# A change to a kernel

A Trainium2 kernel in Tile. Each change is traced through the code before it is run; then its result is given, and at the end why.

## The reference

~~~python
import numpy as np
import jax
import jax.numpy as jnp
def _softmax(x, axis=-1):
    return jax.nn.softmax(x, axis=axis)
def _gelu(x):
    return jax.nn.gelu(x, approximate=True)
def _silu(x):
    return jax.nn.silu(x)
def _sigmoid(x):
    return jax.nn.sigmoid(x)
def _layernorm(x, axis=-1, eps=1e-05):
    m = jnp.mean(x, axis=axis, keepdims=True)
    v = jnp.var(x, axis=axis, keepdims=True)
    return (x - m) / jnp.sqrt(v + eps)
def _scatter_add(tgt, idx, src, axis=0):
    return tgt.at[idx].add(src)
def _segment_sum(src, seg, n):
    return jax.ops.segment_sum(src, seg, n)
kernel_name = 'mk_adaln_d1_jaxref_r4_bd6188'
def setup_inputs(seed: int=0):
    np.random.seed(seed)
    _w = jnp.asarray
    def _L0_attn_setup():
        import jax, jax.numpy as jnp
        import numpy as np
        D_MODEL = 256
        N_HEADS = 16
        SEQ_LEN = 512
        BATCH = 4
        D_HEAD = D_MODEL // N_HEADS
        key = jax.random.key(seed)
        ks = jax.random.split(key, 5)
        s = 1.0 / np.sqrt(D_MODEL)
        x = jax.random.normal(ks[0], (BATCH, SEQ_LEN, D_MODEL), dtype=jnp.float32)
        W_qkv = jax.random.uniform(ks[1], (3 * D_MODEL, D_MODEL), jnp.float32, -s, s)
        b_qkv = jax.random.uniform(ks[2], (3 * D_MODEL,), jnp.float32, -s, s)
        W_o = jax.random.uniform(ks[3], (D_MODEL, D_MODEL), jnp.float32, -s, s)
        b_o = jax.random.uniform(ks[4], (D_MODEL,), jnp.float32, -s, s)
        return {'x': x, 'W_qkv': W_qkv, 'b_qkv': b_qkv, 'W_o': W_o, 'b_o': b_o}
    _L0_attn_in = _L0_attn_setup()
    def _L0_ffn_setup():
        import jax, jax.numpy as jnp
        import numpy as np
        D_MODEL, D_FF, N_EXPERTS, TOP_K = (256, 512, 8, 2)
        B, S = (2, 512)
        key = jax.random.key(seed)
        k1, k2, k3, k4 = jax.random.split(key, 4)
        scale = 0.02
        return {'x': jax.random.normal(k1, (B, S, D_MODEL), dtype=jnp.float32), 'gate_w': jax.random.normal(k2, (D_MODEL, N_EXPERTS), dtype=jnp.float32) * scale, 'w1': jax.random.normal(k3, (N_EXPERTS, D_MODEL, D_FF), dtype=jnp.float32) * scale, 'w2': jax.random.normal(k4, (N_EXPERTS, D_FF, D_MODEL), dtype=jnp.float32) * scale}
    _L0_ffn_in = _L0_ffn_setup()
    _L0_c = _w((lambda *s: np.random.randn(*s).astype(np.float32) * 0.05)(4, 256))
    _L0_wmod = _w((lambda *s: np.random.randn(*s).astype(np.float32) * 0.05)(256, 6 * 256) * 256 ** (-0.5))
    _d = {'L0_attn_x': _L0_attn_in['x'], 'L0_attn_W_qkv': _L0_attn_in['W_qkv'], 'L0_attn_b_qkv': _L0_attn_in['b_qkv'], 'L0_attn_W_o': _L0_attn_in['W_o'], 'L0_attn_b_o': _L0_attn_in['b_o'], 'L0_ffn_gate_w': _L0_ffn_in['gate_w'], 'L0_ffn_w1': _L0_ffn_in['w1'], 'L0_ffn_w2': _L0_ffn_in['w2'], 'L0_c': _L0_c, 'L0_wmod': _L0_wmod}
    _x0 = _d['L0_attn_x']
    _d['L0_attn_x'] = jax.random.normal(jax.random.fold_in(jax.random.key(seed), 1), (4, 1024, 256), dtype=_x0.dtype)
    del _x0
    return _d
def reference(L0_attn_x, L0_attn_W_qkv, L0_attn_b_qkv, L0_attn_W_o, L0_attn_b_o, L0_ffn_gate_w, L0_ffn_w1, L0_ffn_w2, L0_c, L0_wmod):
    def _L0_attn_ref(x, W_qkv, b_qkv, W_o, b_o):
        import jax, jax.numpy as jnp
        import numpy as np
        D_MODEL = 256
        N_HEADS = 16
        SEQ_LEN = 512
        BATCH = 4
        D_HEAD = D_MODEL // N_HEADS
        b, t, d = x.shape
        qkv = x @ W_qkv.T + b_qkv
        qkv = qkv.reshape(b, t, 3, N_HEADS, D_HEAD)
        Q, K, V = jnp.moveaxis(qkv, 2, 0)
        Q = Q.transpose(0, 2, 1, 3)
        K = K.transpose(0, 2, 1, 3)
        V = V.transpose(0, 2, 1, 3)
        scores = jnp.einsum('bhqd,bhkd->bhqk', Q, K) / np.sqrt(D_HEAD)
        causal = jnp.triu(jnp.full((t, t), -jnp.inf, dtype=scores.dtype), k=1)
        attn = jax.nn.softmax(scores + causal, axis=-1)
        O = jnp.einsum('bhqk,bhkd->bhqd', attn, V)
        O = O.transpose(0, 2, 1, 3).reshape(b, t, d)
        return O @ W_o.T + b_o
    def _L0_ffn_ref(x, gate_w, w1, w2):
        import jax, jax.numpy as jnp
        import numpy as np
        D_MODEL, D_FF, N_EXPERTS, TOP_K = (256, 512, 8, 2)
        B, S = (2, 512)
        router_logits = jnp.einsum('bsd,de->bse', x, gate_w)
        top_logits, top_idx = jax.lax.top_k(router_logits, TOP_K)
        top_w = jax.nn.softmax(top_logits, axis=-1)
        combine = jnp.sum(jax.nn.one_hot(top_idx, N_EXPERTS, dtype=x.dtype) * top_w[..., None], axis=-2)
        h = jax.nn.silu(jnp.einsum('bsd,edf->ebsf', x, w1))
        y = jnp.einsum('ebsf,efd->ebsd', h, w2)
        out = jnp.einsum('ebsd,bse->bsd', y, combine)
        return out
    x = L0_attn_x
    mod = (_silu(L0_c) @ L0_wmod).reshape(L0_c.shape[0], 6, 1, -1)
    sa, ca, ga, sb, cb, gb = (mod[:, 0], mod[:, 1], mod[:, 2], mod[:, 3], mod[:, 4], mod[:, 5])
    ga = (2 * (ga >= 0) - 1) * jnp.maximum(jnp.abs(ga), 0.25)
    gb = (2 * (gb >= 0) - 1) * jnp.maximum(jnp.abs(gb), 0.25)
    h = _layernorm(x, axis=-1) * (1 + ca) + sa
    x = x + ga * _L0_attn_ref(h, L0_attn_W_qkv, L0_attn_b_qkv, L0_attn_W_o, L0_attn_b_o)
    h = _layernorm(x, axis=-1) * (1 + cb) + sb
    x = x + gb * _L0_ffn_ref(h, L0_ffn_gate_w, L0_ffn_w1, L0_ffn_w2)
    return x
_drawn_inputs = setup_inputs
def setup_inputs(seed=0):
    import zlib
    import numpy as np
    out = dict(_drawn_inputs(seed))
    spreads = {}
    factors = {'L0_attn_W_qkv': 7.467,
     'L0_attn_b_qkv': 8.0,
     'L0_attn_W_o': 5.903,
     'L0_attn_b_o': 21.513,
     'L0_ffn_gate_w': 4.912,
     'L0_ffn_w1': 4.274,
     'L0_ffn_w2': 4.233,
     'L0_c': 3.062,
     'L0_wmod': 3.011}
    for name, (base, spread) in spreads.items():
        noise = np.random.default_rng([zlib.crc32(name.encode()), seed]).standard_normal(out[name].shape)
        drawn = base * np.exp(spread * noise) if base else spread * noise
        out[name] = jnp.asarray(drawn.astype(out[name].dtype))
    for name, factor in factors.items():
        out[name] = (out[name] * factor).astype(out[name].dtype)
    return out
~~~

## The kernel

This version passes the check below. Parts that the changes do not touch are left out, as marked.

~~~python
from collections import deque
from contextlib import ExitStack
import concourse.bass as bass
import concourse.tile as tile
from concourse import mybir
from concourse.masks import make_identity
from concourse._compat import with_exitstack
F32 = mybir.dt.float32
I32 = mybir.dt.int32
BF16 = mybir.dt.bfloat16
AF = mybir.ActivationFunctionType
ALU = mybir.AluOpType
AX = mybir.AxisListType
PSUM = bass.MemoryType.PSUM
DRAM = bass.MemoryType.DRAM
P = 128
D = 256
NDC = D // P
H = 16
DH = D // H
HW = 32
NQD = H * HW // P
E = 8
FF = 512
NFC = FF // P
BLK = 256
RW = D + 3
EPS = 1e-5
MASKED = -(2.0**127)
SCALE = 1.0 / DH**0.5
def layer_norm_pieces(nc, pool, x_b, eps, tag):
# ... lines 32 to 34 left out
    def stats(t):
        st = pool.tile([P, 6], F32, tag=f"st{tag}", name=f"st{tag}")
# ... lines 37 to 60 left out
    nc.scalar.activation(out, ps, AF.Identity, bias=bias, scale=scale)
# ... lines 62 to 79 left out
):
    nc = tc.nc
    B, T, _ = x.shape
    NT = T // P
    NH = T // 512
    NTOK = B * T
# ... lines 86 to 88 left out
    NB = NFULL + NHALF
    EARLY = -(-(2 * (NTOK - T) - E * (BLK - 1)) // BLK)
    ROWS = NTOK + BLK
    JUNK = E * ROWS
    const = ctx.enter_context(tc.tile_pool(name="const", bufs=1))
    xpool = ctx.enter_context(tc.tile_pool(name="xpool", bufs=1))
    dram = ctx.enter_context(tc.tile_pool(name="dram", bufs=1, space=DRAM))
    slots = dram.tile([JUNK + BLK, RW], F32, name="slots")
    blank = dram.tile([BLK, RW], F32, name="blank")
    mods = dram.tile([B, 4, D], F32, name="mods")
    def ctile(shape, name, dtype=F32):
        return const.tile(shape, dtype, tag=name, name=name)
    xs = [xpool.tile([P, NT, D], F32, tag=f"x{b}", name=f"x{b}") for b in range(B)]
    x_view = x.rearrange("b (t p) d -> b p t d", p=P)
# ... lines 103 to 110 left out
    for j in range(4):
        nc.gpsimd.affine_select(
            out=extra, in_=extra, compare_op=ALU.not_equal, fill=-1.0, base=-HW * j - DH,
            pattern=[[0, 1]], channel_multiplier=1,
# ... lines 115 to 117 left out
    nc.gpsimd.affine_select(
        out=cmask[:, 512 - P : 512], in_=cmask[:, 512 - P : 512], compare_op=ALU.is_ge, fill=MASKED,
        base=0, pattern=[[-1, P]], channel_multiplier=1,
    )
    qmask, unit = ctile([P, P], "qmask", BF16), ctile([P, P], "unit", BF16)
    nc.gpsimd.tensor_copy(qmask, cmask[:, 512 - P : 512])
    nc.gpsimd.tensor_copy(unit, ident)
    lower, upto = ctile([P, E, E], "lower"), ctile([P, E, E], "upto")
    for mask, op in ((lower, ALU.is_gt), (upto, ALU.is_ge)):
        nc.gpsimd.memset(mask, 1.0)
        nc.gpsimd.affine_select(
            out=mask, in_=mask, compare_op=op, fill=0.0, base=0,
            pattern=[[1, E], [-1, E]], channel_multiplier=0,
        )
    before, ones = ctile([P, P], "before"), ctile([P, P], "ones")
    nc.gpsimd.memset(ones, 1.0)
    nc.gpsimd.memset(before, 1.0)
    nc.gpsimd.affine_select(
        out=before, in_=before, compare_op=ALU.is_gt, fill=0.0, base=0,
        pattern=[[1, P]], channel_multiplier=-1,
    )
    def counted(pattern, name, base=0, channel=0):
        shape = [P, *(n for _, n in pattern)]
        i = ctile(shape, name + "_i", I32)
        nc.gpsimd.iota(i, pattern=pattern, base=base, channel_multiplier=channel)
        f = ctile(shape, name)
        nc.gpsimd.tensor_copy(f, i)
        return i, f
    token = counted([[T, B], [P, NT]], "token", 0, 1)[0]
    batch = counted([[1, B], [0, NT]], "batch")[1]
    batches = counted([[0, BLK // P], [1, B]], "batches")[1]
    ebase = counted([[ROWS, E]], "ebase")[1]
    steps = counted([[BLK, NTOK // BLK]], "steps")[1]
    sizes = EARLY, NFULL - EARLY, NHALF
    blocks = counted([[1, max(sizes)]], "blocks")[1]
    tables = [ctile([P, 2, n], f"table{i}", I32) for i, n in enumerate(sizes)]
    blank_at = ctile([P, E], "blank_at", I32)
    taken, taken2 = ctile([P, E + 1], "taken"), ctile([P, E + 1], "taken2")
    cumt = ctile([P, NT + 1, E], "cumt")
    nc.gpsimd.memset(cumt, 0.0)
    eps = ctile([P, 1], "eps")
    nc.gpsimd.memset(eps, EPS)
    top_w = ctile([P, B, 2, NT], "top_w")
    modT = ctile([P, 4, B], "modT")
# ... lines 162 to 215 stand in the diff
    def apart(inst, group, others, reason):
        for o in others:
            tc.declare_no_dep(inst, group=o, reason=reason)
        tc.add_to_no_dep_group(group, inst)
    def in_order(inst):
        tc.keep_in_program_order(inst)
    def route_pieces(b, misc):
        route = {}
        def begin():
            route["md"] = tmp("md", [P, 2, D])
            for k in range(2):
                nc.sync.dma_start(out=route["md"][:, k, :], in_=mods[b, 2 + k, :].partition_broadcast(P))
            route["ln"], route["ln_pieces"] = layer_norm_pieces(nc, rp, xs[b], eps, "b")
        def ln(*ks):
            for k in ks:
                route["ln_pieces"][k]()
        def row(t):
            if t == 0:
                route["hr"], route["lg"] = tmp("hr", [P, NT, RW]), tmp("lg", [P, NT, E])
            mv, rs = route["ln"]
            r = route["hr"][:, t, 0:D]
            in_order(nc.vector.scalar_tensor_tensor(
                r, xs[b][:, t, :], mv[:, t, 0:1], route["md"][:, 0, :], ALU.subtract, ALU.mult
            ))
            nc.vector.scalar_tensor_tensor(r, r, rs[:, t : t + 1], route["md"][:, 1, :], ALU.mult, ALU.add)
        def turned(half, dc):
            if dc == 0:
                route["h2T"] = tmp("h2T", [P, NDC, 512])
            ps = misc()
            for i in range(4):
                nc.tensor.transpose(
                    ps[:, i * P : (i + 1) * P], route["hr"][:, 4 * half + i, dc * P : (dc + 1) * P], ident
                )
            nc.scalar.copy(route["h2T"][:, dc, :], ps)
        def logits(half):
            ps = misc()
            for i in range(4):
                for dc in range(NDC):
# ... lines 254 to 348 left out
        ps = misc()[:, 0:E]
# ... lines 350 to 398 left out
    def early_pieces(misc):
# ... lines 400 to 406 left out
        def rest():
# ... lines 408 to 440 left out
    NJ = BLK // P
# ... lines 442 to 447 left out
        table, at = tables[grid[i][0]], grid[i][1]
# ... lines 449 to 478 left out
        for dc in range(NDC):
# ... lines 480 to 483 left out
    def hidden(xt, w, bank, hs):
        n = xt.shape[2]
        nf = 512 // n
        for fc0 in range(0, NFC, nf):
# ... lines 488 to 495 left out
            nc.scalar.activation(hs[:, fc0 : fc0 + nf, :], ps, AF.Silu)
        return hs
    def answered(i, xb, hs, w, gs, ps, y):
# ... lines 499 to 505 left out
        for j in range(nj):
            nc.vector.tensor_tensor(y[:, j, :], ps[:, j, :], gs[:, j, :], ALU.mult)
            added = nc.gpsimd.indirect_dma_start(
                out=out_rows, out_offset=bass.IndirectOffsetOnAxis(ap=xb[:, j, D : D + 1].bitcast(I32), axis=0),
                in_=y[:, j, :], in_offset=None, bounds_check=NTOK - 1, oob_is_err=False, compute_op=ALU.add,
            ).ins
            others = (f"block{i}", "begun last") if i < FIRST else (f"block{i}",)
            apart(added, f"block{i}", others, "a token is once at most in a block, and early ones have none of the last batch")
    FIRST = 2
    with ExitStack() as actx:
        def pool(name, bufs, **kw):
            return actx.enter_context(tc.tile_pool(name=name, bufs=bufs, **kw))
        xnp = pool("xnp", 1)
        apool = pool("apool", 1)
        ocp = pool("ocp", 3)
        nrm = pool("nrm", 2)
        wgp = pool("wgp", 1)
        small = pool("small", 3)
        htp = pool("htp", 1)
        qkc = pool("qkc", 2)
        pp = pool("pp", 10)
        mxp = pool("mxp", 3)
        dnp = actx.enter_context(tc.tile_pool(name="dnp", bufs=3, space=DRAM))
        ps_sc = pool("ps_sc", 7, space=PSUM)
        ps_av = pool("ps_av", 1, space=PSUM)
        def atile(shape, name):
            return apool.tile(shape, F32, tag=name, name=name)
        def load(ap_in, shape, name, eng=nc.sync):
# ... lines 534 to 557 stand in the diff
        qTs, kTs = [None] * 3, [None] * 3
        for i in ((NU - 3) % 3, (NU - 2) % 3):
            qTs[i], kTs[i] = atile([P, T], f"qT{i}"), atile([P, T], f"kT{i}")
# ... lines 561 to 579 stand in the diff
                for f in pieces:
                    f()
                st["hT", b] = htp.tile([P, NDC, T], F32, tag="hT", name="hT")
            def piece(half, dc):
                def run():
                    if dc == 0:
                        st["xn", b] = normalized(nc, xnp, xs[b], *st["ln", b], half, "a")
                    transposed(
                        nc, misc(), st["xn", b], dc, ident,
                        st["hT", b][:, dc, half * 512 : (half + 1) * 512],
                        scale1[:, dc, b : b + 1], modT[:, dc, b : b + 1],
                    )
                return run
            out = [piece(h, dc) for h in range(NH) for dc in range(NDC)]
            return [lambda f=out[0]: (begin(), f())] + out[1:]
        def v_pieces(b):
            def piece(t):
                def run():
                    ps = misc()
                    for dc in range(NDC):
                        nc.tensor.matmul(
                            ps[:, 0:D], st["hT", b][:, dc, t * P : (t + 1) * P], wv_s[:, dc, :],
                            start=(dc == 0), stop=(dc == NDC - 1),
                        )
                    nc.vector.tensor_tensor(
                        vaug[b % 2][:, t, :, 0:DH],
                        ps[:, 0:D].rearrange("p (h d) -> p h d", d=DH),
                        bv_s.rearrange("p (h d) -> p h d", d=DH),
                        ALU.add,
                    )
                return run
            return [piece(t) for t in range(NT)]
        def qk_pieces(b, c):
            def piece(which, part):
                def run():
                    if part == 0:
                        st[which, b, c] = qkc.tile([P, T], F32, tag=which, name=which)
                    w = wq_s if which == "qc" else wk_s
                    cols = slice(part * 256, (part + 1) * 256)
                    ps = misc()[:, 0:256]
                    for dc in range(NDC):
                        nc.tensor.matmul(
                            ps, w[:, dc, c * P : (c + 1) * P], st["hT", b][:, dc, cols],
                            start=(dc == 0), stop=(dc == NDC - 1),
                        )
                    bias, scale = (bq_s, SCALE) if which == "qc" else (bk_s, 1.0)
                    nc.scalar.activation(
                        st[which, b, c][:, cols], ps, AF.Identity, bias=bias[:, c : c + 1], scale=scale
                    )
                return run
            return [piece(w, part) for part in range(T // 256) for w in ("qc", "kc")]
        def spread(u):
            def run():
                b, qd = divmod(u, NQD)
                nc.sync.dma_start(out=qTs[u % 3][DH : P : HW, :], in_=zrows)
                for src, dst in ((st["qc", b, qd // 2], qTs[u % 3]), (st["kc", b, qd // 2], kTs[u % 3])):
                    for j in range(4):
                        r = 64 * (qd % 2) + DH * j
                        nc.sync.dma_start(out=dst[HW * j : HW * j + DH, :], in_=src[r : r + DH, :])
            return run
        m_steps = (
            [(3 - i, 0) for i in range(4)] + [(4 + i, 0) for i in range(4)] + [(7 - i, 1) for i in range(4)]
        )
        def m_step(u, i, j):
            qt, kb = m_steps[i]
            half = qt // 4
            last = kb == half
            n = (qt % 4 + 1) * P if last else 512
            ps = bank("ps_max")
            r = HW * j
            nc.tensor.matmul(
                ps[:, 0:n], qTs[u % 3][r : r + HW, qt * P : (qt + 1) * P],
                kTs[u % 3][r : r + HW, kb * 512 : kb * 512 + n], start=True, stop=True,
            )
            if not last:
                if ("mf", u) not in st:
                    st["mf", u] = mxp.tile([P, 4, 4], F32, tag="mf", name="mf")
                nc.vector.tensor_reduce(st["mf", u][:, j, qt - 4 : qt - 3], ps, AX.X, ALU.max)
                return
            if ("mx", u, half) not in st:
                st["mx", u, half] = mxp.tile([P, 4, 4], F32, tag="mx", name="mx")
            nc.vector.tensor_tensor_reduce(
                out=unused[:, 0:n], in0=ps[:, 0:n], in1=cmask[:, 512 - n : 512], scale=1.0,
                scalar=st["mf", u][:, j, qt - 4 : qt - 3] if kb else MASKED, op0=ALU.add, op1=ALU.max,
                accum_out=st["mx", u, half][:, j, qt % 4 : qt % 4 + 1],
            )
        def max_rows(u, half):
            def run():
                ps = misc()[0:16, 0:P]
                nc.tensor.transpose(ps, st["mx", u, half].rearrange("p j i -> p (j i)"), ident)
                rows = mxp.tile([16, P], F32, tag="rows", name="rows")
                nc.scalar.copy(rows, ps)
                nc.sync.dma_start(
# ... lines 673 to 678 stand in the diff
            r0 = max(0, kt - 4 * qb) * P
            n = 512 - r0
            ps = bank("ps_s")
            r = HW * j
            nc.tensor.matmul(
                ps[:, 0:n], kTs[u % 3][r : r + HW, kt * P : (kt + 1) * P],
                qTs[u % 3][r : r + HW, qb * 512 + r0 : (qb + 1) * 512], start=True, stop=kt < 4 * qb,
            )
            return ps
        def weigh(i, scores, tiled):
            qb, kt = s_steps[i]
            n = 512 - max(0, kt - 4 * qb) * P
            if kt >= 4 * qb:
                w = HW if tiled else P
                for ps in scores:
                    for k in range(0, P, w):
                        nc.tensor.matmul(ps[k : k + w, 0:P], qmask[:, k : k + w], unit, start=False, stop=True)
            return [exponential(ps, n) for ps in scores]
        def exponential(ps, n):
            pt = pp.tile([P, 512], F32, tag="pt", name="pt")
            nc.scalar.activation(pt[:, 0:n], ps[:, 0:n], AF.Exp)
            return pt
        def av_step(u, i, pts):
            b, qd = divmod(u, NQD)
            qb, kt = s_steps[i]
            r0 = max(0, kt - 4 * qb) * P
            if kt == 0:
                st["av"] = ps_av.tile([P, 512], F32, tag="av", name="av")
            av = st["av"]
            for j in range(4):
                nc.tensor.matmul(
                    av[HW * j : HW * (j + 1), r0:512], vaug[b % 2][:, kt, 4 * qd + j, :],
                    pts[j][:, 0 : 512 - r0], start=(kt == 0), stop=(kt == 4 * qb + 3),
# ... lines 712 to 717 left out
            if ("oc", b, qd // 2) not in st:
                st["oc", b, qd // 2] = ocp.tile([P, T], F32, tag="oc", name="oc")
            oc = st["oc", b, qd // 2]
# ... lines 721 to 726 left out
            def invert():
# ... lines 728 to 734 left out
                st["rec", u, qb] = rec
            def divide():
                rec = st.pop(("rec", u, qb))
                nc.gpsimd.tensor_tensor(
                    oc[at : at + 64, cols], oc[at : at + 64, cols], rec[at : at + 64, :], ALU.mult
                )
            return [invert, divide]
        def gate_pieces(b):
            def load():
                st["ga"] = ga = wgp.tile([P, D], F32, tag="ga", name="ga")
                nc.sync.dma_start(out=ga, in_=mods[b, 0, :].partition_broadcast(P))
            def gate_bias():
                in_order(nc.vector.tensor_tensor(st["ga"], bo_s, st["ga"], ALU.mult))
            def add(t):
                in_order(nc.vector.tensor_tensor(xs[b][:, t, :], xs[b][:, t, :], st["ga"], ALU.add))
            def weigh():
                st["wg", b] = wgp.tile([P, 2, D], F32, tag="wg", name="wg")
                nc.gpsimd.tensor_tensor(
                    st["wg", b], wo_s, st["ga"].unsqueeze(1).to_broadcast([P, 2, D]), ALU.mult
                )
            return [load, gate_bias] + [lambda t=t: add(t) for t in range(NT)], [load, weigh]
        def wo_pieces(b):
            def piece(t):
                def run():
                    ps = misc()
                    for c in range(2):
                        nc.tensor.matmul(
                            ps[:, 0:D], st["oc", b, c][:, t * P : (t + 1) * P], st["wg", b][:, c, :],
                            start=(c == 0), stop=(c == 1),
                        )
                    nc.vector.tensor_tensor(xs[b][:, t, :], xs[b][:, t, :], ps[:, 0:D], ALU.add)
                    if t % 4 == 3:
                        at = slice(t - 3, t + 1)
                        begun = nc.sync.dma_start(out=out_view[b, :, at, :], in_=xs[b][:, at, :]).ins
                        if b < B - 1:
                            apart(begun, "begun", ("begun",), "each token is written once")
                        else:
                            others = "begun", "begun last", *(f"block{i}" for i in range(FIRST))
# ... lines 773 to 787 stand in the diff
                w = xs[1 + i].rearrange("p t d -> p (t d)")
                kc = qkc.tile([P, T], F32, tag="kc", name="kc")
                xb = kc[:, 0 : NJ * RW].rearrange("p (j d) -> p j d", d=RW)
                fetch_rows(i, xb)
                half = NDC * FF
                wa, wb = load_weights(
                    i, w[:, 0:half].rearrange("p (c f) -> p c f", f=FF),
                    w[:, half : 2 * half].rearrange("p (c d) -> p c d", d=D),
                )
                first[i].update(xb=xb, wa=wa, wb=wb)
            def prepare(i):
                if i == 0:
                    h = st["first hs"] = htp.tile([P, NDC, T], F32, tag="hT", name="hT")
                    for k in range(FIRST):
                        first[k]["hs"] = h[:, k, :].rearrange("p (c n) -> p c n", n=BLK)
                    for name in ("xt", "y"):
                        qc = qkc.tile([P, T], F32, tag="qc", name="qc")
                        for k in range(FIRST):
                            first[k][name] = qc[:, 512 * k : 512 * (k + 1)].rearrange("p (a n) -> p a n", n=BLK)
                f = first[i]
                share = mxp.tile([P, 4, 4], F32, tag="mf", name="mf")[:, 0:NJ, 0:B]
                gs = xs[0][:, B + NJ * i : B + NJ * (i + 1), :]
                f["xt"] = turned(f["xb"], misc().rearrange("p (c n) -> p c n", n=BLK), f["xt"])
                f["gs"] = gates_of(f["xb"], share, gs)
            def loads():
                for i in range(FIRST):
                    load(i)
            return [*early_pieces(misc), loads, lambda: None] + [lambda i=i: prepare(i) for i in range(FIRST)]
        def first_hidden(i):
            f = first[i]
            hidden(f["xt"], f["wa"], misc, f["hs"])
        def first_answer(i):
# ... lines 820 to 826 stand in the diff
        step = 0
# ... lines 828 to 847 stand in the diff
                for k in range(B):
# ... lines 849 to 855 stand in the diff
                    choices, last = map(deque, route_pieces(b - 1, misc))
                if (b, qd, i) == (B - 1, 1, 2):
                    sends = last
                    ends, table, rest, *loads = first_pieces()
                    for k, f in enumerate((ends, table, rest)):
                        sends[k] = lambda f=f, send=sends[k]: (send(), f())
                    sends.extend(loads)
# ... lines 863 to 882 stand in the diff
                    if todo:
                        todo.popleft()()
                if gates:
                    gates.popleft()()
                early = b == B - 1 and (qd, i) < (1, 2)
                sending = early or not choices
                for _ in range(2 - i % 2 if b == B - 1 and not early else 1):
                    if choices and not (early and len(choices) < 19):
                        choices.popleft()()
                if sends and sending:
                    sends.popleft()()
                step += 1
            while b + 1 < B and len(todo) > 1:
                todo.popleft()()
            if u + 1 < NU:
                todo.appendleft(max_rows(u + 1, 1))
        finish(pending)
        late = wo_pieces(B - 1)
        for f in late[: NT // 2]:
            f()
        first_hidden(0)
        invert, divide = (f for _, f in soon)
# ... lines 905 to 911 left out
    with ExitStack() as ectx:
        def pool(name, bufs, **kw):
            return ectx.enter_context(tc.tile_pool(name=name, bufs=bufs, **kw))
# ... lines 915 to 950 left out
        sends.extend(lambda e=e: blanks(e) for e in range(0, E, 2))
# ... lines 952 to 955 left out
        ready, last = None, None
        for i in range(FIRST, NB + 2):
# ... lines 958 to 988 left out
            if last is not None:
                answered(
                    *last, ps_y.tile([P, NJ, D], F32, tag="y", name="ps_y"),
# ... lines 992 to 995 left out
            last = (i, xb1, hs, wb1, gs1) if ready is not None and i <= NB else None
            ready = new
def kernel(**inputs):
# ... lines 999 to 1002 left out
    def by_head(m):
        padded = np.zeros((H, HW, m.shape[1]), m.dtype)
# ... lines 1005 to 1009 left out
    wo = by_head(np.ascontiguousarray(a["attn_W_o"].T))
    wo[0, DH] = a["attn_b_o"]
# ... lines 1012 to 1028 left out
    for name, v in laid.items():
        v = np.ascontiguousarray(v)
        arrays[f"in_{name}_dram"] = v
        args.append(
            nc.dram_tensor(f"in_{name}_dram", v.shape, mybir.dt.from_np(v.dtype), kind="ExternalInput").ap()
        )
    args.append(nc.dram_tensor("out_0_dram", laid["x"].shape, F32, kind="ExternalOutput").ap())
# ... lines 1036 to 1039 left out
~~~

## The check

Each version is built for the chip and then run in the instruction-level simulator with its race detector on. The run must end, and the outputs must be finite and agree with the reference within bounds. A version can fail by a data race, a semaphore race, a deadlock, NaN or inf, wrong values, a read of memory that it has not written, or a refusal by the build. The simulator fills memory that was never written with NaN and refuses most reads of bytes that still belong to an earlier tile. Tile gives a tile its slot at its first write; tiles of one tag take their slots in the order in which the code first writes them, while other ready work may be reordered; a deadlock over slots is found when the kernel is built.

## Change 1, to the kernel above

~~~diff
--- before.py
+++ after.py
@@ -162,54 +162,7 @@
     scale1 = ctile([P, 2, B], "scale1")
     gw = ctile([P, NDC, E], "gw")
     wq_s, wk_s = ctile([P, NDC, D], "wq_s"), ctile([P, NDC, D], "wk_s")
-    with tc.tile_pool(name="setup", bufs=1) as sp, tc.tile_pool(name="setup2", bufs=2) as sp2, tc.tile_pool(
-        name="setup_ps", bufs=2, space=PSUM
-    ) as sps:
-        sc = sp.tile([P, NDC, B], F32, name="sc")
-        nc.scalar.dma_start(out=sc, in_=cT.rearrange("(c p) b -> p c b", p=P))
-        wm = sp.tile([P, NDC, 6 * D], F32, name="wm")
-        nc.scalar.dma_start(out=wm, in_=wmod.rearrange("(c p) n -> p c n", p=P))
-        for w, w_s in ((wq, wq_s), (wk, wk_s)):
-            padded = sp2.tile([P, NDC, H, HW], F32, name="padded")
-            nc.sync.dma_start(out=padded, in_=w.rearrange("(c p) (h w) -> p c h w", p=P, w=HW))
-            nc.gpsimd.tensor_copy(w_s.rearrange("p c (h d) -> p c h d", d=DH), padded[:, :, :, 0:DH])
-        nc.scalar.activation(sc, sc, AF.Silu)
-        ps_m = sps.tile([P, 4, B], F32, name="ps_m")
-        for n in range(4):
-            for dc in range(NDC):
-                nc.tensor.matmul(
-                    ps_m[:, n, :], wm[:, dc, n * P : (n + 1) * P], sc[:, dc, :],
-                    start=(dc == 0), stop=(dc == NDC - 1),
-                )
-        nc.vector.tensor_copy(modT, ps_m)
-        nc.vector.tensor_scalar(scale1[:, 0:2, :], modT[:, 2:4, :], 1.0, None, ALU.add)
-        rest = sp.tile([B, 4, D], F32, name="rest")
-        for n in range(2):
-            ps_g = sps.tile([B, 512], F32, name="ps_g")
-            for dc in range(NDC):
-                nc.tensor.matmul(
-                    ps_g, sc[:, dc, :], wm[:, dc, 512 * (n + 1) : 512 * (n + 2)],
-                    start=(dc == 0), stop=(dc == NDC - 1),
-                )
-            nc.vector.tensor_copy(rest[:, 2 * n : 2 * n + 2, :], ps_g.rearrange("b (i d) -> b i d", d=D))
-        rows = sp.tile([B, 4, D], F32, name="rows")
-        g = rest[:, 0:4:3, :]
-        sg = sp.tile([B, 2, D], F32, name="sg")
-        nc.gpsimd.tensor_scalar(sg, g, 0.0, 2.0, ALU.is_ge, ALU.mult)
-        nc.vector.scalar_tensor_tensor(g, g, -1.0, g, ALU.mult, ALU.max)
-        nc.vector.tensor_scalar(g, g, 0.25, None, ALU.max)
-        nc.vector.scalar_tensor_tensor(rows[:, 0:2, :], sg, -1.0, g, ALU.add, ALU.mult)
-        nc.gpsimd.tensor_scalar(rows[:, 2, :], rest[:, 2, :], 1.0, None, ALU.add)
-        nc.gpsimd.tensor_copy(rows[:, 3, :], rest[:, 1, :])
-        nc.scalar.dma_start(out=mods, in_=rows)
-    with tc.tile_pool(name="fill", bufs=1) as fp:
-        fill = fp.tile([P, BLK // P, RW], F32, name="fill")
-        nc.gpsimd.memset(fill, 0.0)
-        nc.gpsimd.iota(
-            fill[:, :, D].bitcast(I32), pattern=[[0, BLK // P]], base=NTOK, channel_multiplier=0
-        )
-        for rows in (blank, slots[JUNK : JUNK + BLK, :]):
-            nc.scalar.dma_start(out=rows.rearrange("(p j) d -> p j d", p=P), in_=fill)
+    sc = ctile([P, NDC, B], "sc")
     rp = ctx.enter_context(tc.tile_pool(name="rp", bufs=1))
     def tmp(name, shape, dtype=F32):
         return rp.tile(shape, dtype, tag=name, name=name)
@@ -534,24 +487,35 @@
             t = atile(shape, name)
             eng.dma_start(out=t, in_=ap_in)
             return t
+        nc.scalar.dma_start(out=sc, in_=cT.rearrange("(c p) b -> p c b", p=P))
+        wm = [[pp.tile([P, 512], F32, tag="pt", name="wm") for _ in range(NDC)] for _ in range(3)]
+        def load_modulation(n, eng):
+            for dc in range(NDC):
+                eng.dma_start(out=wm[n][dc], in_=wmod[dc * P : (dc + 1) * P, 512 * n : 512 * (n + 1)])
+        load_modulation(0, nc.scalar)
+        padded = []
+        for name, w in (("qc", wq), ("kc", wk)):
+            padded.append(qkc.tile([P, T], F32, tag=name, name="padded").rearrange("p (c h w) -> p c h w", c=NDC, w=HW))
+            nc.sync.dma_start(out=padded[-1], in_=w.rearrange("(c p) (h w) -> p c h w", p=P, w=HW))
         bq_s, bk_s = atile([P, 2], "bq_s"), atile([P, 2], "bk_s")
         for src, dst in ((bq, bq_s), (bk, bk_s)):
             for a in range(2):
-                nc.scalar.dma_start(
-                    out=dst[64 * a : 64 * a + 64, :],
-                    in_=src.rearrange("(j w) n -> j w n", w=HW)[:, 0:DH, a : NQD : 2],
-                )
-        nc.vector.tensor_scalar(bq_s, bq_s, SCALE, None, ALU.mult)
+                nc.sync.dma_start(
+                    out=dst[64 * a : 64 * (a + 1), :],
+                    in_=src.rearrange("(j w) n -> j w n", w=HW)[:, 0:DH, a:NQD:2],
+                )
         wv_s = load(wv.rearrange("(c p) n -> p c n", p=P), [P, NDC, D], "wv_s")
-        bv_s = load(bv.partition_broadcast(P), [P, D], "bv_s", nc.scalar)
-        for b in range(1, B):
-            nc.sync.dma_start(out=xs[b], in_=x_view[b])
+        bv_s = load(bv.partition_broadcast(P), [P, D], "bv_s")
+        for n in (1, 2):
+            load_modulation(n, nc.sync)
         wo_s = atile([P, 2, D], "wo_s")
         for h in range(H):
             r = DH * (h % 8)
             nc.sync.dma_start(out=wo_s[r : r + DH, h // 8, :], in_=wo[HW * h : HW * h + DH, :])
         bo_s = load(wo[DH : DH + 1, :].to_broadcast([P, D]), [P, D], "bo_s")
         nc.sync.dma_start(out=gw, in_=gate_w.rearrange("(c p) e -> p c e", p=P))
+        for b in range(1, B):
+            nc.sync.dma_start(out=xs[b], in_=x_view[b])
         NU = B * NQD
         vaug = [None] * 2
         vaug[B % 2] = atile([P, NT, H, HW], f"vaug{B % 2}")
@@ -561,19 +525,60 @@
         vaug[(B - 1) % 2] = atile([P, NT, H, HW], f"vaug{(B - 1) % 2}")
         i = (NU - 1) % 3
         qTs[i], kTs[i] = atile([P, T], f"qT{i}"), atile([P, T], f"kT{i}")
-        for v in vaug:
-            nc.gpsimd.memset(v[:, :, :, DH:HW], 1.0)
         for i in range(3):
             nc.gpsimd.memset(qTs[i], 0.0)
             nc.scalar.copy(kTs[i], extra.to_broadcast([P, T]))
-        unused = atile([P, 512], "unused")
+            if i < 2:
+                nc.gpsimd.tensor_copy(
+                    (wq_s, wk_s)[i].rearrange("p c (h d) -> p c h d", d=DH), padded[i][:, :, :, 0:DH]
+                )
+        for v in vaug:
+            nc.gpsimd.memset(v[:, :, :, DH:HW], 1.0)
         zrows = dnp.tile([4, T], F32, tag="zrows", name="zrows")
         nc.sync.dma_start(out=zrows, in_=qTs[0][0:4, :])
+        unused = atile([P, 512], "unused")
         st = {}
         def bank(name):
             return ps_sc.tile([P, 512], F32, tag="sc", name=name)
         def misc():
             return bank("ps_mi")
+        def modulate():
+            nc.scalar.activation(sc, sc, AF.Silu)
+            ps = bank("ps_m")[:, 0 : 4 * B].rearrange("p (n b) -> p n b", b=B)
+            for n in range(4):
+                for dc in range(NDC):
+                    nc.tensor.matmul(
+                        ps[:, n, :], wm[0][dc][:, n * P : (n + 1) * P], sc[:, dc, :],
+                        start=(dc == 0), stop=(dc == NDC - 1),
+                    )
+            nc.vector.tensor_copy(modT, ps)
+            nc.vector.tensor_scalar(scale1[:, 0:2, :], modT[:, 2:4, :], 1.0, None, ALU.add)
+        def modulate_rest():
+            def tile():
+                return ocp.tile([P, T], F32, tag="oc", name="mod")[0:B].rearrange("b (i d) -> b i d", d=D)
+            rest, rows, sg = tile(), tile(), tile()[:, 0:2]
+            for n in range(2):
+                ps = bank("ps_g")[0:B]
+                for dc in range(NDC):
+                    nc.tensor.matmul(ps, sc[:, dc, :], wm[n + 1][dc], start=(dc == 0), stop=(dc == NDC - 1))
+                in_order(nc.vector.tensor_copy(rest[:, 2 * n : 2 * n + 2, :], ps.rearrange("b (i d) -> b i d", d=D)))
+            g = rest[:, 0:4:3, :]
+            nc.vector.tensor_scalar(sg, g, 0.0, 2.0, ALU.is_ge, ALU.mult)
+            nc.vector.scalar_tensor_tensor(g, g, -1.0, g, ALU.mult, ALU.max)
+            nc.vector.tensor_scalar(g, g, 0.25, None, ALU.max)
+            nc.vector.scalar_tensor_tensor(rows[:, 0:2, :], sg, -1.0, g, ALU.add, ALU.mult)
+            nc.vector.tensor_scalar(rows[:, 2, :], rest[:, 2, :], 1.0, None, ALU.add)
+            nc.vector.tensor_copy(rows[:, 3, :], rest[:, 1, :])
+            nc.sync.dma_start(out=mods, in_=rows)
+        def blank_rows():
+            fill = ocp.tile([P, T], F32, tag="oc", name="fill")[:, 0 : BLK // P * RW]
+            fill = fill.rearrange("p (j d) -> p j d", d=RW)
+            nc.gpsimd.memset(fill, 0.0)
+            nc.gpsimd.iota(
+                fill[:, :, D].bitcast(I32), pattern=[[0, BLK // P]], base=NTOK, channel_multiplier=0
+            )
+            for rows in (blank, slots[JUNK : JUNK + BLK, :]):
+                nc.sync.dma_start(out=rows.rearrange("(p j) d -> p j d", p=P), in_=fill)
         def ln_pieces(b):
             def begin():
                 st["ln", b], pieces = layer_norm_pieces(nc, small, xs[b], eps, "a")
@@ -673,6 +678,27 @@
                     out=qTs[u % 3][DH : P : HW, half * 512 : (half + 1) * 512], in_=rows
                 )
             return run
+        def m_alone(u, i):
+            qt, kb = m_steps[i]
+            half = qt // 4
+            last = kb == half
+            n = (qt % 4 + 1) * P if last else 512
+            kind = ("mx", u, half) if last else ("mf", u)
+            if kind not in st:
+                st[kind] = mxp.tile([P, 4, 4], F32, tag=kind[0], name=kind[0])
+            pss = []
+            for j in range(4):
+                pss.append(bank("ps_max"))
+                r = HW * j
+                nc.tensor.matmul(
+                    pss[j][:, 0:n], qTs[u % 3][r : r + HW, qt * P : (qt + 1) * P],
+                    kTs[u % 3][r : r + HW, kb * 512 : kb * 512 + n], start=True, stop=not last,
+                )
+            if last:
+                for ps in pss:
+                    nc.tensor.matmul(ps[:, n - P : n], unit, qmask, start=False, stop=True)
+            for j, ps in enumerate(pss):
+                nc.vector.tensor_reduce(st[kind][:, j, qt % 4 : qt % 4 + 1], ps[:, 0:n], AX.X, ALU.max)
         s_steps = [(qb, kt) for qb in range(NH) for kt in range(4 * qb + 4)]
         def s_step(u, i, j):
             qb, kt = s_steps[i]
@@ -773,15 +799,6 @@
                             apart(begun, "begun last", others, "the first blocks have no tokens of the last batch")
                 return run
             return [piece(t) for t in range(NT)]
-        for f in (
-            ln_pieces(0) + qk_pieces(0, 0) + [spread(0)] + qk_pieces(0, 1)
-            + [spread(1)] + v_pieces(0)
-        ):
-            f()
-        for i in range(len(m_steps)):
-            for j in range(4):
-                m_step(0, i, j)
-        max_rows(0, 0)()
         first = [{} for _ in range(FIRST)]
         def first_pieces():
             def load(i):
@@ -820,7 +837,7 @@
             f = first[i]
             ps = misc().rearrange("p (j d) -> p j d", d=D)
             answered(i, f["xb"], f["hs"], f["wb"], f["gs"], ps, f["y"])
-        todo = deque([max_rows(0, 1)])
+        todo = deque()
         soon = deque()
         gates, choices, sends = deque(), deque(), deque()
         pending = None
@@ -828,20 +845,53 @@
         def finish(av):
             for k, f in enumerate(av_step(*av)):
                 soon.append((step + 3 + 2 * k, f))
+        modulate()
+        for f in ln_pieces(0) + qk_pieces(0, 0) + [spread(0), modulate_rest] + qk_pieces(0, 1) + [spread(1)]:
+            f()
+        values = deque(v_pieces(0))
+        for i in range(4):
+            m_alone(0, i)
+        values.popleft()()
+        max_rows(0, 0)()
+        for i in range(4, 8):
+            m_alone(0, i)
+            while len(values) > 7 - i:
+                values.popleft()()
+        blank_rows()
+        st["rest"] = ln_pieces(1) + qk_pieces(1, 0), v_pieces(1) + qk_pieces(1, 1)
+        todo.extend(st["rest"][0][:10])
+        gates.extend(gate_pieces(0)[0])
+        def four_heads(u, i):
+            pts = weigh(i, [s_step(u, i, j) for j in range(4)], True)
+            if pending is not None:
+                finish(pending)
+            return u, i, pts
+        for i in range(8, 12):
+            m_alone(0, i)
+            pending = four_heads(0, i - 8)
+        nc.vector.tensor_tensor(st["mx", 0, 1], st["mx", 0, 1], st["mf", 0], ALU.max)
+        max_rows(0, 1)()
+        for i in range(4):
+            m_alone(1, i)
+            todo.popleft()()
+        todo.appendleft(max_rows(1, 0))
+        step = 4
         for u in range(NU):
             b, qd = divmod(u, NQD)
             if u + 2 < NU:
                 spread(u + 2)()
-            if qd == 0 and b + 1 < B:
+            if u > 0 and qd == 0 and b + 1 < B:
                 st["rest"] = ln_pieces(b + 1) + qk_pieces(b + 1, 0), v_pieces(b + 1) + qk_pieces(b + 1, 1)
             if b + 1 < B:
                 one, two = st["rest"]
-                todo.extend((one[:10], one[10:], two[:10], two[10:])[qd])
+                if u > 0:
+                    todo.extend((one[:10], one[10:], two[:10], two[10:])[qd])
             if qd == 1 and 0 < b < B - 1:
                 todo.extend(wo_pieces(b - 1))
             if qd == 0:
                 biases, weights = gate_pieces(b)
-                gates.extend(biases)
+                if u > 0:
+                    gates.extend(biases)
             if qd == 2 and b < B - 1:
                 gates.extend(weights)
             if u == NU - 2:
@@ -849,7 +899,7 @@
                     nc.sync.dma_start(out=gb[:, k, :], in_=mods[k, 1, :].partition_broadcast(P))
             if qd == 2 and 0 < b < B - 1:
                 choices, sends = map(deque, route_pieces(b - 1, misc))
-            for i in range(len(s_steps)):
+            for i in range(4 if u == 0 else 0, len(s_steps)):
                 if (b, qd, i) == (B - 1, 0, 7):
                     todo.extend(wo_pieces(b - 1))
                 if (b, qd, i) == (B - 1, 0, 8):
@@ -863,20 +913,19 @@
                 if (b, qd, i) == (B - 1, 1, 4):
                     gates.extend(weights)
                 pts, scores = [], []
-                together = u + 1 == NU
-                for j in range(4):
+                if u + 1 == NU:
+                    pending = four_heads(u, i)
+                for j in range(4 if u + 1 < NU else 0):
                     scores.append(s_step(u, i, j))
-                    if u + 1 < NU:
-                        m_step(u + 1, i, (j + 2) % 4)
-                    if together and j == 3:
-                        pts.extend(weigh(i, scores, True))
-                    elif j % 2 and not together:
+                    m_step(u + 1, i, (j + 2) % 4)
+                    if j % 2:
                         pts.extend(weigh(i, scores[j - 1 :], j == 1))
-                    if j == (3 if together else 1) and pending is not None:
+                    if j == 1 and pending is not None:
                         finish(pending)
-                if u + 1 < NU and m_steps[i] == (4, 0):
-                    todo.appendleft(max_rows(u + 1, 0))
-                pending = u, i, pts
+                if u + 1 < NU:
+                    pending = u, i, pts
+                    if m_steps[i] == (4, 0) and u > 0:
+                        todo.appendleft(max_rows(u + 1, 0))
                 while soon and soon[0][0] <= step:
                     soon.popleft()[1]()
                 for _ in range(2 if (b, qd) == (B - 1, 0) else 1):
~~~

### Trace

1. The hunks in diff order:
- Setup and fill pools go; `sc` becomes a const tile of 2·4·4 = 32 bytes.
- The load hunk puts `wm` in six `pp` slots (tag `pt`) and `padded` in `qkc` (tags `qc`, `kc`). `bq_s`/`bk_s` now load on sync, the line `nc.vector.tensor_scalar(bq_s, bq_s, SCALE, None, ALU.mult)` is removed, and `xs[1..3]` load later.
- The init hunk moves the `w_s` copies and memsets, and adds `modulate`, `modulate_rest` and `blank_rows` (banks of tag `sc`, `ocp` tag `oc`).
- `m_alone` is new: four `sc` banks, tags `mx` and `mf`.
- The prologue loop goes; a new prologue runs units 0 and part of 1.
- The main loop starts at i = 4 for u = 0, and `four_heads` serves the last unit.

2. Modulation columns. `wm[0]` holds columns 0:512, and `modulate` takes n = 0..3 at n·128, so `modT` gets sa, sa, ca, ca as before. `wm[1]` holds 512:1024 (ga, sb) and `wm[2]` 1024:1536 (cb, gb), so `rest` is ga, sb, cb, gb. `rest[:, 0:4:3, :]` is ga and gb; `sg` is taken before `g` is overwritten. `rows` 0..3 come out as ga, gb, 1+cb, sb, as in the old code. Moving two ops from gpsimd to vector alters no operand, and all are in SBUF.

3. Do the `oc` slots clash? `rest`, `sg` and `rows` fill three slots, `fill` is the fourth and the unit tiles follow. `fill` waits for one of these three slots to be released; the last readers of `rest` and `sg` are the `rows[:, 3, :]` copy or earlier work, none of which waits on `fill`. The width is 4·256 = 1024 = T, and `fill` uses 2·259 = 518. No cycle forms.

4. The `pt` slots: `wm` takes 6 of 10. `modulate` frees two and `modulate_rest` four, both before the first exponential in code order. `four_heads` makes four exponentials and then finishes the previous four, so 8 are live at most. At i = 4 in the loop two new ones join four old ones before `finish`. This fits.

5. `padded` is 2·16·32 = 1024 floats, a full `qc` tile. The `qc` order is padded, (0,0), (0,1), (1,0) with two slots. (0,1) waits for the gpsimd copy that reads `padded`; (1,0) waits for `spread(1)`, already written. Writers of `wq_s` and `wk_s` precede `qk_pieces`.

6. `m_alone` mask. `cmask` keeps p − k ≥ 0, so `qmask[q, k]` is MASKED for k > q. `lhsT=unit, rhs=qmask` gives `qmask` itself on a [q, k] tile, the right orientation; in `weigh` the operands swap for [k, q]. The diagonal block is `n - P : n`, with n = (qt%4+1)·128. For qt = 3 that is 384:512, for qt = 0 it is 0:128. The first matmul has `start=True` over 0:n, so its columns' bits are set and the mask adds, as the Trainium skill states for PSUM. The four row tiles write four different banks, so its warning on row tiles sharing a bank is not met by them. The mask uses all 128 rows, after the score matmul in PE order.

7. Maximum of the second half. For i = 4..7, `mf` gets indices qt%4 = 0..3; for i = 8..11, `mx, 0, 1` gets 3..0; then one `tensor_tensor` max joins them. `max_rows(0, 1)` follows. Unit 1 runs i = 0..3 alone (qt 3..0, complete for half 0), then `max_rows(1, 0)` goes to the front of `todo`, and the loop's `m_step(1, 4..11)` does the rest. The `u > 0` guard stops a second `max_rows(1, 0)`. `mx` tiles in order are (0,0), (0,1), (1,0), (1,1) on three slots; the fourth follows the release of (0,0).

8. Does the maximum row in `qTs[0]` spoil later maxima? `max_rows(0, 0)` writes columns 0:512 only; `m_alone(0, 4..11)` reads columns 512:1024, whose row DH is still zero from `spread`. It does not.

9. Queues. `values` starts at 8: one pop, then at i = 4 pops down to 3, i = 5 to 2, i = 6 to 1, i = 7 to 0. All V pieces precede the first `av_step`, and precede `hT` of batch 1. `todo` holds 10, loses 4, gains one, so 7 remain for eight loop trips. `finish` for kt = 3 runs in the loop with `step = 4`, the same number as before.

10. Biases. The loads of `bq_s` still fetch `bq` unchanged. The old code then multiplied: `nc.vector.tensor_scalar(bq_s, bq_s, SCALE, None, ALU.mult)`. Is that product made elsewhere in the new text? `bias, scale = (bq_s, SCALE)` feeds `nc.scalar.activation(... AF.Identity, bias=..., scale=scale)`. The Trainium skill gives an ACTIVATE as `func(scale * in + bias)`, so the scale reaches `ps` and not the bias. No added line names `SCALE`, and the host function is outside the diff; since the earlier version passes with the multiplication, the host delivers `bq` unscaled. So q = 0.25·(Wh) + bq instead of 0.25·(Wh + bq), an excess of 0.75·bq.

11. Size of that excess. `b_qkv` is uniform in ±1/16, times 8, so ±0.5, and the excess has a spread near 0.75·0.29 ≈ 0.22 per component. `W_qkv` is ±0.467 and h is about unit size with 256 inputs, so k has a spread near 0.27·16 ≈ 4.3. Over 16 components the logit shift is about 4·0.22·4.3 ≈ 3.7. It varies with the key, so the softmax does not cancel it. The row maximum is computed from the same q, so exponents stay at or below about zero and nothing overflows. The shift goes through attention into x, the routing and the output.

12. Remaining places. `mods` is written by sync before `gate_pieces(0)` reads it, since `modulate_rest` comes first in the code and `mods` is a tile. `blank` and `slots` are written in `blank_rows` before any routing, which starts at batch 2. PSUM pools hold 7 + 1 banks. `unused` is only moved after `zrows`.

13. Weighing. Slots, masks, maxima and queues close on the printed lines. The removed scaling of `bq_s` has no replacement and takes effect on every schedule, with finite results. The forecast is finite but wrong outputs.

Verdict before the run: it gives wrong values (chance of passing: 4 in 100).

### Result

The version gave wrong values.

~~~text
output 0 (4, 1024, 256): relative error 5.950e-01 (under 2e-2 is asked for); farthest at (0, 446, 48): -7.200772285461426 for 7.033106327056885
~~~

## Trying a fix

Step 10 found it: `bq_s` lost its `SCALE`, so queries carry 0.75·bq too much. Step 11's logit shift accounts for finite but large errors, such as 5.950e-01 overall and -7.200772285461426 for 7.033106327056885 at (0, 446, 48). The key bias needs no factor. The query-bias product must return before `qk_pieces` reads it.

~~~diff
--- before.py
+++ after.py
@@ -505,4 +505,5 @@
                     in_=src.rearrange("(j w) n -> j w n", w=HW)[:, 0:DH, a:NQD:2],
                 )
+        nc.vector.tensor_scalar(bq_s, bq_s, SCALE, None, ALU.mult)
         wv_s = load(wv.rearrange("(c p) n -> p c n", p=P), [P, NDC, D], "wv_s")
         bv_s = load(bv.partition_broadcast(P), [P, D], "bv_s")
~~~

The activation then forms SCALE·ps + SCALE·bq, as the passing kernel did. Tile orders the product after both `bq_s` loads and before the first `qk_pieces` read. It takes no slot and adds one in-place vector operation. The mask orientation, the maxima, the modulation columns and the queue counts recount correctly. The remaining risk is a second numerical fault hidden under the large first error, or one resting on left-out lines. Chance of passing: 92 in 100.

The patched version passed the check.

The run confirms that the removed product was the fault; the patched version was not run on a chip. The patch cures the fault with one in-place operation on `bq_s` and adds only the order that its data need. It keeps the rest of the change and gives up only the removal of that line. `bk_s` needs no such mend, since its activation has scale 1.0.

## Why change 1 failed

The rule is the one that step 10 takes from the Trainium skill's page on ScalarE: the scale of an ACTIVATE multiplies its input, and the bias is added unscaled. Before the change, the product on `bq_s` gave both terms the same factor. A chip would compute the same wrong queries, because the fault is in the instructions issued and not in their order; no chip run is shown.

The trace in hindsight. The verdict before the run was right. Step 10 decided it, and step 11's estimate recounts to about 3.7. Step 10's view of the left-out host code was an inference from the passing version; the patched version bears it out.

Step 2 is false in "Moving two ops from gpsimd to vector": three move, the `sg` and `rows[:, 2, :]` scalars and the `rows[:, 3, :]` copy. Step 12 is false in "routing, which starts at batch 2": `if qd == 2 and 0 < b < B - 1` first holds at b = 1, routing batch 0.

The patched version keeps the slots, `m_alone`, the masks and the queues, so those doubts close for the simulator.

To carry over. When set-up code is moved or rewritten, account for each deleted arithmetic line, and check whether an activation's scale also reaches its bias: in `func(scale * in + bias)` it does not, so a bias scaled beforehand must stay scaled.
